# A change to a kernel

A Trainium2 kernel in raw Bass. Each change is traced through the code before it is run; then its result is given, and at the end why.

## The inputs

From the reference program:

~~~python
kernel_name = 'mk_gnn_resnorm_d4_gnn_r16_f1b5cd'
~~~

The reference program's inputs, by name, type and shape:

~~~text
x: float32 [6250, 160]
src: int32 [100000]
dst: int32 [100000]
edge_attr_16: float32 [100000, 16]
edge_attr_3: float32 [100000, 3]
edge_attr_4: float32 [100000, 4]
edge_attr_64: float32 [100000, 64]
node_vec1: float32 [6250, 1]
L0_gnn_gamma_s: float32 [64]
L0_gnn_beta_s: float32 [64]
L0_gnn_gamma_v: float32 [32]
L0_gnn_Ws_src: float32 [64, 64]
L0_gnn_Wv_src: float32 [32, 32]
L0_gnn_Ws_dst: float32 [64, 64]
L0_gnn_Wv_dst: float32 [32, 32]
L0_gnn_W_rbf: float32 [16, 224]
L0_gnn_W_alpha: float32 [96, 64]
L0_gnn_alpha_dot: float32 [1, 4, 16]
L0_gnn_Ws_val: float32 [96, 64]
L0_gnn_Wv_val: float32 [128, 32]
L0_gnn_Wg: float32 [64, 32]
L0_gnn_w2_ss: float32 [64]
L0_gnn_w2_sv: float32 [64]
L0_gnn_w2_vs: float32 [32]
L0_gnn_w2_vv0: float32 [32]
L0_gnn_w2_vv1: float32 [32]
L0_gnn_Ws_vlin: float32 [96, 64]
L0_gnn_Wv_vlin: float32 [128, 32]
L0_gnn_Wps: float32 [64, 64]
L0_gnn_Wpv: float32 [32, 32]
L1_gnn_W_skip0: float32 [64, 96]
L1_gnn_W_skip1: float32 [32, 32]
L1_gnn_W_nl0: float32 [64, 64]
L1_gnn_W_nl1: float32 [32, 32]
L1_gnn_W_fc1: float32 [64, 64]
L1_gnn_W_fc2: float32 [64, 224]
L1_gnn_W_out_s: float32 [96, 96]
L1_gnn_W_out_v: float32 [128, 32]
L2_gnn_Wfc1: float32 [16, 64]
L2_gnn_Wfc2: float32 [64, 192]
L2_gnn_Wsc0: float32 [64, 64]
L2_gnn_Wsc1: float32 [32, 32]
L2_gnn_Wl1_0: float32 [64, 64]
L2_gnn_Wl1_1: float32 [32, 32]
L2_gnn_Wl2_s: float32 [96, 64]
L2_gnn_Wl2_v: float32 [96, 32]
L2_gnn_Wa: float32 [96, 1]
L3_gnn_lin1_ws: float32 [64, 64]
L3_gnn_lin1_wv: float32 [32, 32]
L3_gnn_fc_w1: float32 [64, 64]
L3_gnn_fc_w2: float32 [64, 224]
L3_gnn_sc_ws: float32 [64, 96]
L3_gnn_sc_wv: float32 [32, 32]
L3_gnn_lin2_ws: float32 [96, 96]
L3_gnn_lin2_wv: float32 [128, 32]
~~~

## The kernel

This version passes the check below. Parts that the changes do not touch are left out, as marked.

~~~python
import concourse.bass as bass
from concourse import mybir
from contextlib import ExitStack
P = 128
G = 2
F = 160
CS, CV = 64, 32
EA16, EA64, EA3 = 10, 26, 90
RD, RS = EA3, 64 + 9
RH, TPW = 10, 544
NEG = 1.0e30
EPS = 1e-5
# ... lines 13 to 25 left out
    def at(self, k):
        return k + self.base
# ... lines 28 to 33 left out
def build(nc, ins, out, N, E, CH):
# ... lines 35 to 37 left out
    NB, NBX, T, NP = sizes(N, E, CH)
# ... lines 39 to 42 left out
    with ctx:
# ... lines 44 to 62 left out
        def mark(name, total):
            if name not in known:
                known[name] = Mark(sem(name))
            known[name].base += known[name].total
            known[name].total = total
            return known[name]
# ... lines 69 to 71 left out
                eng.sem_inc(s.h, 4 * s.per)
        QP = NP // 4
# ... lines 74 to 79 stand in the diff
        ACC = sb("ACC", [P, ACCW])
        node_a = sb("node_a", [P, NBX])
        ident = sb("ident", [P, P])
# ... lines 83 to 89 left out
        w_specs = {
            "rbf0": (32, 448), "alpha0": (96, 160), "val0": (P, 32), "svlin0": (96, 64), "vvlin0": (P, 32),
# ... lines 92 to 103 stand in the diff
        efr = sb("efr", [P, 4, G * 64])
        gat = sb("gat", [P, 4, G, F])
# ... lines 106 to 125 left out
        msg = sb("msg", [P, 2, G, F])
# ... lines 127 to 139 left out
        hw = sb("hw", [P, 2, G, 164])
        xT = mTb[:, :, 0:256]
        xnT = mTb[:, :, 256:512]
# ... lines 143 to 148 stand in the diff
        y_s = hw[:, :, 0, 0:160]
        sgm = th[:, :, 0, :]
# ... lines 151 to 158 left out
        wprep = sem("wprep")
# ... lines 160 to 204 left out
        def load(dst, src):
            loads.append((dst, src))
        A = ins
# ... lines 208 to 226 left out
        for h in range(4):
            k, r = h // 2, 40 * (h % 2)
            load(W["proj0"][r:r + 16, 160 * k:160 * k + 64], A["L0_gnn_Wps"][16 * h:16 * h + 16, :])
            for i in range(3):
                load(W["proj0"][r + 16 + 8 * i:r + 24 + 8 * i, 160 * k + 64 + 32 * i:160 * k + 96 + 32 * i],
# ... lines 232 to 234 left out
        for i in range(3):
            r, c = slice(i, 96, 3), slice(32 * i, 32 * i + 32)
            load(W["tv0"][r, 32 * i:32 * i + 32], A["L0_gnn_Wv_src"])
# ... lines 238 to 248 stand in the diff
        load(W["sc_s"][64:96, :], A["L0_gnn_w2_vv0"].rearrange("(c o) -> c o", o=1))
        load(W["sc_v"][0:64, :], A["L0_gnn_w2_sv"].rearrange("(c o) -> c o", o=1))
        load(W["sc_v"][64:96, :], A["L0_gnn_w2_vs"].rearrange("(c o) -> c o", o=1))
# ... lines 252 to 272 stand in the diff
            def _(sp):
                sp.wait_ge(setup_zero, 1)
                sp.dma_start(X[:, :, :], A["x"].rearrange("(b p) f -> p b f", p=P)).then_inc(x_in, 16)
# ... lines 276 to 284 left out
            def _(ve):
                for k in zeroed:
# ... lines 287 to 291 left out
                def scale(name, r0, r1, by):
                    nc.vector.tensor_scalar_mul(W[name][r0:r1, :], W[name][r0:r1, :], by).then_inc(wprep, 1)
                ve.wait_ge(weights_in, 16 * len(loads))
                scale("os1", 0, 96, 1 / 32)
                scale("ov1", 0, 64, R3 / 32)
                scale("ov1", 64, 96, 1 / 32)
# ... lines 298 to 312 stand in the diff
                scale("ov3", 96, 128, 128 ** -0.5 / 32 / R2)
                scale("sc_s", 64, 96, 1 / R3)
# ... lines 315 to 321 stand in the diff
                ve.wait_ge(wpe, 1)
                nc.vector.tensor_copy(W["svT"][:, :], BK[0][0:64, 0:96]).then_inc(wprep, 1)
                nc.vector.tensor_copy(W["ad"][:, :], BK[1][:, 0:64]).then_inc(wprep, 1)
                nc.vector.tensor_copy(node_a[:, :], BK[3][:, 0:NBX]).then_inc(wprep, 1)
                ve.wait_ge(wpe, 2)
                nc.vector.tensor_copy(W["alpha0"][:, 128:160], BK[2][0:96, 0:32]).then_inc(wprep, 1)
                ve.wait_ge(wprep, n + 6)
                scale("alpha0", 64, 96, 1 / R3)
            @block.gpsimd
            def _(po):
                nc.gpsimd.memset(ident[:, :], 0.0).then_inc(ramp_done, 1)
                nc.gpsimd.memset(tril[:, :], 1.0).then_inc(ramp_done, 1)
                po.wait_ge(ramp_done, 2)
                nc.gpsimd.affine_select(out=ident[:, :], in_=ident[:, :], compare_op=ALU.not_equal, fill=1.0,
# ... lines 336 to 345 left out
            def _(pe):
                pe.wait_ge(ramp_done, 7)
                pe.wait_ge(const_ready, 1)
                pe.wait_ge(weights_in, 16 * len(loads))
                pe.wait_ge(x_in, 32)
# ... lines 351 to 357 stand in the diff
        pads_marked = sem("pads_marked")
        zero_tile = sem("zero_tile")
# ... lines 360 to 378 left out
        def bucket_vector(ve, s):
# ... lines 380 to 402 left out
            nc.vector.tensor_tensor_scan(endp, prs, zrow[:, 0:NBX], 0.0, ALU.add, ALU.add).then_inc(off_step, 1)
# ... lines 404 to 406 left out
            nc.vector.tensor_scalar(offp, offp, float(G * P), -1.0, ALU.mult, ALU.add).then_inc(off_step, 1)
            ve.wait_ge(off_step, c + 8)
            nc.vector.tensor_tensor(offp, offp, BK[7][:, 64:64 + NBX], ALU.add).then_inc(off_step, 1)
# ... lines 410 to 427 left out
        def pair_table(ve, s):
            nc.vector.memset(blkacc[:, 0, :], 0.0).then_inc(tbl_step, 1)
            for b in range(NB):
                ve.wait_ge(tbl_step, s * (NB + 2) + b + 1)
                nc.vector.scalar_tensor_tensor(blkacc[:, (b + 1) % 2, :], jrow, endp[:, b:b + 1],
                                               blkacc[:, b % 2, :], ALU.is_ge, ALU.add).then_inc(tbl_step, 1)
# ... lines 434 to 437 left out
        def bucket_tensor(pe, s):
            def add(rows, **kw):
# ... lines 440 to 443 left out
            with pe.Fori(0, HB) as i:
                for u in range(2):
                    pe.wait_ge(picked[s].h, picked[s].done(i, u))
                    add(tmb[:, u, :], start=False, stop=False).then_inc(added[s].h, 1)
# ... lines 448 to 450 left out
            with pe.Fori(0, HB) as i:
                for u in range(2):
                    pe.wait_ge(shifted[s].h, shifted[s].done(i, u))
                    add(eqb[:, u, :], start=False, stop=False).then_inc(added2[s].h, 1)
            add(zrow, start=False, stop=True).then_inc(added2[s].h, 1)
# ... lines 456 to 487 left out
        def table_of(pM, xnT, n, half=0):
            ts, tv_ = W[f"ts{n}"], W[f"tv{n}"]
            nc.tensor.matmul(pM[:, 0:64], xnT[0:64, 0:128], ts[:, 64 * half:64 * half + 64], start=True, stop=True)
            return nc.tensor.matmul(pM[:, 64:160], xnT[0:96, 128:256], tv_[:, 96 * half:96 * half + 96],
                                    start=True, stop=True)
        def by_axis(a):
            return a.rearrange("p (c i) -> p i c", i=3)
# ... lines 495 to 508 left out
        def first_vector(ve):
            def stats(b):
                if b >= 2:
                    ve.wait_ge(first_gathered.h, first_gathered.at(b - 1))
                nc.vector.bn_stats(bn6[:, b % 2, :], X[:, b, 0:64]).then_inc(first_seen.h, 1)
# ... lines 514 to 543 left out
        def first_scalar(ac):
# ... lines 545 to 549 left out
            def copies(b):
# ... lines 551 to 556 left out
                nc.scalar.activation(xT[0:96, u, 128:256], first_pT[u][0:96, 128:256], ACT.Copy,
                                     scale=W["gam_v"][:, :]).then_inc(first_rowsT.h, 1)
            def rows_out(b):
                ac.wait_ge(first_made.h, first_made.at(b + 1))
                if b >= 4:
                    ac.wait_ge(first_stored[b % 4].h, first_stored[b % 4].at(16 * (b // 4)))
                nc.scalar.activation(tb[:, b % 4, :], first_pM[b % 2][:, 0:160], ACT.Copy).then_inc(first_tb_ready.h, 1)
                ac.wait_ge(first_tb_ready.h, first_tb_ready.at(b + 1))
                ac.dma_start(tables[0][b * P:b * P + P, :], tb[:, b % 4, :]).then_inc(first_stored[b % 4].h, 16)
# ... lines 566 to 583 left out
        def first_tensor(pe):
# ... lines 585 to 592 left out
            def make(b):
# ... lines 594 to 598 left out
                table_of(first_pD[b % 2], xT[:, b % 2], 0, 1).then_inc(first_made.h, 1)
# ... lines 600 to 608 left out
        with nc.Block() as block:
# ... lines 610 to 629 left out
            def _(ve):
# ... lines 631 to 637 left out
                nc.vector.reduce_sum(norms[:, 0, :], sq3, AX.X).then_inc(unit_step, 1)
# ... lines 639 to 679 left out
        def product_scalar(i, u, s, slot, L):
            t = tp[:, slot]
            for g in range(G):
                for k in range(3):
                    lo = 96 + L.vs * k
                    last = nc.scalar.activation(t[:, g, lo:lo + 64], s[:, g, :], ACT.Copy,
                                                scale=rec[:, u % 4, g, L.y + k:L.y + k + 1])
            return last
        def product_vector(ve, L, i, u, sv, w, y0, slot, pooled, part1, part2, sv_ready, axes_done):
            s, v = sv[:, :, 0:64], sv[:, :, 64:160].rearrange("p g (i c) -> p g i c", i=3)
            t = tp[:, slot]
            tv = t[:, :, 96:96 + 3 * L.vs].rearrange("p g (i f) -> p g i f", i=3)
# ... lines 692 to 747 left out
        def load_records(sp, L, i, u, done):
            lo, w = L.head
            sp.dma_start(rec[:, u, :, 0:w], L.records[i, u, :, :, lo:lo + w]).then_inc(done, 16)
            sp.dma_start(efr[:, u, 0:G * L.efw].rearrange("p (g f) -> p g f", g=G),
                         L.records[i, u, :, :, L.ef:L.ef + L.efw]).then_inc(done, 16)
        def edge_loop(L):
# ... lines 754 to 769 left out
            zeroed = mark("sums_zeroed", 2 + (L.n == 2))
            TW, VS = L.width, L.vs
# ... lines 772 to 783 left out
            with nc.Block() as block:
# ... lines 785 to 800 left out
                def _(po):
                    if L.n == 2:
                        nc.gpsimd.memset(tp[:, :, :, 64 + 384:64 + 385], 1.0).then_inc(zeroed.h, 1)
# ... lines 804 to 817 left out
                def _(ac):
                    def features(i, u):
                        ac.wait_ge(ef_t.h, ef_t.done(i, u))
                        nc.scalar.activation(efT[0:EW, u % 2, :], pE[0:EW, :], ACT.Copy).then_inc(ef_ready.h, 1)
                    def activated(i, u):
                        ac.wait_ge(hid.h, hid.done(i, u))
                        func, by = {1: (ACT.Relu, 1.0), 2: (ACT.Silu, 0.25), 3: (ACT.Silu, 0.125)}[L.n]
                        nc.scalar.activation(hT[:, u % 2, :], pH, func, scale=by).then_inc(hid_ready.h, 1)
                    def scaled(i, u):
                        ac.wait_ge(w_ready.h, w_ready.done(i, u))
                        for g in range(G):
                            c = slice(224 * g + 64, 224 * g + 160)
                            done = nc.scalar.activation(pW[u % 2][:, c], pW[u % 2][:, c], ACT.Copy,
                                                        scale=rec[:, u % 4, g, L.y0:L.y0 + 1])
                        done.then_inc(w_scaled.h, 1)
                    def axes(i, u):
                        ac.wait_ge(sv_ready.h, sv_ready.done(i, u))
                        t = tp[:, u % 2]
                        for g in range(G):
                            for k in range(3):
                                lo = 64 + 96 + VS * k
                                done = nc.scalar.activation(t[:, g, lo:lo + 64], t[:, g, 0:64], ACT.Copy,
                                                            scale=rec[:, u, g, L.y + k:L.y + k + 1])
# ... lines 841 to 859 left out
                def _(pe):
                    def transposed(i, u, first=False):
# ... lines 862 to 864 left out
                        nc.tensor.transpose(pE[0:EW, :], efr[:, u, 0:EW], ident[:, :]).then_inc(ef_t.h, 1)
# ... lines 866 to 903 left out
                def _(ve):
                    nc.vector.tensor_copy(ramp, iota1[:, :]).then_inc(zeroed.h, 1)
                    nc.vector.memset(ACC[:, 0:NBX * TW], 0.0).then_inc(zeroed.h, 1)
# ... lines 907 to 909 left out
                    def product(i, u, ahead):
                        t, w, row = tp[:, u % 2], w_of(u), gatx[:, u]
                        tv = t[:, :, 160:160 + 3 * VS].rearrange("p g (i f) -> p g i f", i=3)
# ... lines 913 to 951 left out
                    def keep(i, u, b):
# ... lines 953 to 955 left out
                        nc.vector.tensor_tensor(row, row, pS[u % 2][:, 0:TW], ALU.add).then_inc(kept.h, 1)
                    ve.wait_ge(zeroed.h, zeroed.at(2 + (L.n == 2)))
# ... lines 958 to 965 left out
                    for u in range(2, 4):
                        keep(QP - 1, u, block_of(QP - 1, u))
# ... lines 968 to 973 stand in the diff
            copied = mark("copied", NB)
# ... lines 975 to 981 stand in the diff
            GR = 7 if n in (1, 3) else 1
            NG = -(-NB // GR)
            D = 6 + GR
            rooted = mark("rooted", NG)
            inverted = mark("inverted", NG)
            normed = mark("normed", NB)
            rows_t = mark("rows_t", 0 if final else NB)
            rowsT = mark("rowsT", 0 if final else NB)
            made_t = mark("made_t", 0 if final else NB)
# ... lines 991 to 997 stand in the diff
            acc = ACC[:, 0:NBX * TW].rearrange("p (b f) -> p b f", b=NBX)
            with nc.Block() as block:
                @block.vector
                def _(ve):
                    if n == 0:
                        heads = ACC[:, 0:NB * 164].rearrange("p (k f) -> p k f", f=41)
                        nc.vector.tensor_scalar_add(den, heads[:, :, 40], 1e-16).then_inc(prepared.h, 1)
                        ve.wait_ge(prepared.h, prepared.at(1))
                        nc.vector.reciprocal(den, den).then_inc(prepared.h, 1)
                        ve.wait_ge(prepared.h, prepared.at(2))
                    if n == 2:
                        nc.vector.tensor_scalar_max(den[:, 0:NB], acc[:, 0:NB, 384], 1.0).then_inc(prepared.h, 1)
                        ve.wait_ge(prepared.h, prepared.at(1))
                        nc.vector.reciprocal(den[:, 0:NB], den[:, 0:NB]).then_inc(prepared.h, 1)
# ... lines 1012 to 1015 left out
                    if n == 3:
                        nc.vector.tensor_scalar_mul(half_a, node_a[:, 0:NB], 0.5).then_inc(prepared.h, 1)
                        ve.wait_ge(prepared.h, prepared.at(1))
                    def divide(b):
                        if b >= 2:
                            ve.wait_ge(turned.h, turned.at(b - 1))
                        nc.vector.tensor_tensor(msg[:, b % 2, 0, :].rearrange("p (h f) -> p h f", h=4),
                                                acc[:, b, :].rearrange("p (h f) -> p h f", h=4)[:, :, 0:40],
                                                den[:, 4 * b:4 * b + 4].unsqueeze(2).to_broadcast([P, 4, 40]),
                                                ALU.mult).then_inc(divided.h, 1)
                    def gate(b):
                        u = b % 2
                        o_, y = pO[u], msg[:, u, 1, :]
                        if b >= 2:
# ... lines 1030 to 1051 stand in the diff
                            ve.wait_ge(made.h, made.at(b + 1))
                            nc.vector.scalar_tensor_tensor(X[:, b, 0:64], X[:, b, 0:64], 2.0, pO[u][:, 0:64],
                                                           ALU.mult, ALU.add)
                            nc.vector.scalar_tensor_tensor(
                                by_axis(X[:, b, 64:160]), by_axis(X[:, b, 64:160]), 2.0,
# ... lines 1057 to 1067 stand in the diff
                    def stats(b):
                        ve.wait_ge(updated.h, updated.at(b + 1))
                        if b >= 2:
                            ve.wait_ge(gathered.h, gathered.at(b - 1))
                        nc.vector.bn_stats(bn6[:, b % 2, :], X[:, b, :]).then_inc(seen.h, 1)
# ... lines 1073 to 1077 left out
                        ve.wait_ge(rooted.h, rooted.at(j + 1))
                        nc.vector.reciprocal(r, r).then_inc(inverted.h, 1)
                    def norm(b):
# ... lines 1081 to 1089 stand in the diff
                            residual(k - 3)
                        if 0 <= k - 4 < NB:
                            stats(k - 4)
                        if 0 <= k - 5 < NB:
                            aggregate(k - 5)
                        if 0 <= k - 7 < NB and ((k - 6) % GR == 0 or k - 6 == NB):
# ... lines 1096 to 1101 stand in the diff
                        u = b % 2
                        if b >= 2:
                            pe.wait_ge(copied.h, copied.at(b - 1))
                        if n == 0:
                            pe.wait_ge(divided.h, divided.at(b + 1))
                            for k in range(2):
                                last = nc.tensor.transpose(pX_[u][0:80, 128 * k:128 * k + 128],
# ... lines 1109 to 1116 stand in the diff
                                                       ident[:, :])
                        last.then_inc(turned.h, 1)
                    def make(b):
                        u = b % 2
                        pe.wait_ge(copied.h, copied.at(b + 1))
                        if b >= 2:
                            pe.wait_ge(used.h, used.at(b - 1))
                        o_, x_, a_ = pO[u], xT[:, u], aT[:, u]
                        if n == 0:
                            for k in range(2):
                                last = nc.tensor.matmul(o_[:, 0:160], x_[0:80, 128 * k:128 * k + 128],
                                                        W["proj0"][:, 160 * k:160 * k + 160],
# ... lines 1129 to 1153 stand in the diff
                        if b >= 1:
                            pe.wait_ge(rowsT.h, rowsT.at(b))
                        nc.tensor.transpose(pT[0:96, 0:128], X[:, b, 0:96], ident[:, :])
                        nc.tensor.transpose(pT[0:96, 128:256], X[:, b, 64:160], ident[:, :])\
                            .then_inc(rows_t.h, 1)
                    def make_table(b):
# ... lines 1160 to 1166 stand in the diff
                        if k < NB:
                            turn(k)
                        if not final and 0 <= k - D - 3 < NB:
                            make_table(k - D - 3)
                        if not final and 0 <= k - D - 2 < NB:
                            turn_normed(k - D - 2)
# ... lines 1173 to 1185 stand in the diff
                        ac.wait_ge(turned.h, turned.at(b + 1))
                        if b >= 2:
                            ac.wait_ge(made.h, made.at(b - 1))
# ... lines 1189 to 1195 stand in the diff
                        ac.wait_ge(rows_t.h, rows_t.at(b + 1))
                        if b >= 2:
                            ac.wait_ge(made_t.h, made_t.at(b - 1))
                        nc.scalar.activation(xnT[0:96, u, :], pT[0:96, 0:256], ACT.Copy).then_inc(rowsT.h, 1)
                    def rows_out(b):
                        ac.wait_ge(made_t.h, made_t.at(b + 1))
# ... lines 1202 to 1216 stand in the diff
                            copies(k)
                        if not final and 0 <= k - D - 3 < NB:
                            rows_out(k - D - 3)
                        if not final and 0 <= k - D - 2 < NB:
                            copies_normed(k - D - 2)
# ... lines 1222 to 1230 stand in the diff
                                sp.dma_start(out[lo * P:full * P, :].rearrange("(b p) f -> p b f", p=P),
# ... lines 1232 to 1245 stand in the diff
            rec_in = [mark(f"rec_in{u}", 32 * QP) for u in range(4)]
            gat_in = [mark(f"gat_in{u}", 32 * QP) for u in range(4)]
# ... lines 1248 to 1312 left out
            with nc.Block() as block:
# ... lines 1314 to 1344 left out
                def _(po):
# ... lines 1346 to 1366 left out
                    def part(i, u, sv, ready, used, slot, pooled):
                        po.wait_ge(ready.h, ready.done(i, u))
                        po.sem_inc(pool_tick, 1)
                        po.wait_ge(used.h, used.free(i, u, 1))
# ... lines 1371 to 1387 left out
                def _(ac):
                    def copy_product(i, u, turned_, copied_, read, into):
                        ac.wait_ge(read.h, read.free(i, u, 1))
                        for g in range(G):
                            ac.wait_ge(turned_.h, turned_.done(i, u, g + 1))
                            nc.scalar.activation(into[:, g, :], pT[g][:, :], ACT.Copy).then_inc(copied_.h, 1)
                    def step(at):
# ... lines 1395 to 1397 left out
                        if a:
# ... lines 1399 to 1401 left out
                            nc.scalar.activation(ohT[:, a[1] % 4].rearrange("p g e -> p (g e)"), pE[:, 128:384],
                                                 ACT.Copy).then_inc(copied.h, 1)
# ... lines 1404 to 1431 left out
                        if b:
# ... lines 1433 to 1443 left out
                            nc.scalar.activation(th2[:, :, 64:96], th[:, s2, :, 64:96], ACT.Copy,
                                                 bias=0.5, scale=0.5).then_inc(squashed.h, 1)
                    pipeline(ac, step)
                @block.tensor
                def _(pe):
                    def product_turned(i, u, slot, ready, axes_, turned_, other_copied, other):
                        pe.wait_ge(axes_.h, axes_.done(i, u))
                        pe.wait_ge(ready.h, ready.done(i, u))
                        for g in range(G):
                            if other:
                                pe.wait_ge(other_copied.h, other_copied.done(*other, g + 1))
                            for k in range(4):
                                lo = product_columns(k)
# ... lines 1457 to 1514 left out
                            nc.tensor.matmul(pW[:, 0:448], efT[0:32, a[1] % 2, :], W["rbf0"][:, :],
                                             start=True, stop=True).then_inc(w_ready.h, 1)
# ... lines 1517 to 1532 left out
                def _(ve):
# ... lines 1534 to 1536 left out
                    def message(i, u):
                        ve.wait_ge(dst_ready.h, dst_ready.done(i, u))
                        ve.wait_ge(gat_in[u % 4].h, gat_in[u % 4].at((i + u // 4) * 32 + 32))
                        nc.vector.tensor_tensor(msg[:, u % 2], gat[:, u % 4], pB[:, 0:320].rearrange(
                            "p (g f) -> p g f", g=G), ALU.add).then_inc(msg_ready.h, 1)
# ... lines 1542 to 1556 left out
                    def gates(i, u):
                        for g in range(G):
                            last = nc.vector.tensor_tensor(
                                vsv[:, u % 2, g, 64:160].rearrange("p (i c) -> p i c", i=3),
                                pVv[:, g, 160:256].rearrange("p (i c) -> p i c", i=3),
                                th2[:, g, 64:96].unsqueeze(1).to_broadcast([P, 3, 32]), ALU.mult)
                        last.then_inc(gated.h, 1)
# ... lines 1564 to 1572 left out
                    def highest(i, u):
                        ve.wait_ge(xm_t.h, xm_t.done(i, u))
                        nc.vector.reduce_max(tm[:, :], pX[:, :].rearrange("p (h e) -> p h e", h=4),
                                             AX.X).then_inc(top.h, 1)
# ... lines 1577 to 1595 left out
                    def keep(i, u, block, d):
# ... lines 1597 to 1607 left out
                        nc.vector.tensor_tensor(row, row, pS, ALU.add).then_inc(kept.h, 1)
# ... lines 1609 to 1709 left out
~~~

## The check

Each version is built for the chip and then run in the instruction-level simulator with its race detector on. The run must end, and the outputs must be finite and agree with the reference within bounds. A version can fail by a data race, a semaphore race, a deadlock, NaN or inf, wrong values, a read of memory that it has not written, or a refusal by the build. The simulator fills memory that was never written with NaN and refuses most reads of bytes that still belong to an earlier tile. The race detector takes semaphore waits and drains, with what follows from them, as order. Queue order serves between TensorE's matmuls and transposes, except in the row-tile case below; on another engine it does not order a compute instruction's write after an earlier compute instruction's read, whatever the distance. It also counts as data races, when nothing orders them, two engines on one PSUM bank and 32-partition quadrant, reads included; two matmuls from different row tiles of one tiling mode into one bank and quadrant; and two Pool instructions in which different Q7 cores both read or both write the same 16 partitions, the cores being counted from each operand's start partition. A wait on an engine's compute instruction covers its earlier compute instructions. Most reads of SBUF or PSUM bytes last written under another tensor's name are refused, padding included.

## Change 1, to the kernel above

~~~diff
--- before.py
+++ after.py
@@ -74,6 +74,7 @@
         rec_dst = nc.dram_tensor("rec_dst", (NP * G * P, RD), fp32).ap()
         rec_src = nc.dram_tensor("rec_src", (NP * G * P, RS), fp32).ap()
         tables = [nc.dram_tensor(f"table{n}", (NB * P, 224 if n in (1, 3) else F), fp32).ap() for n in range(4)]
+        skips = [nc.dram_tensor(f"skip{n}", (NB * P, 192), fp32).ap() for n in range(4)]
         rec_dst_v = rec_dst.rearrange("(i u p g) r -> i u p g r", u=4, g=G, p=P)
         rec_src_v = rec_src.rearrange("(i u p g) r -> i u p g r", u=4, g=G, p=P)
         X = sb("X", [P, NBX, F])
@@ -92,12 +93,12 @@
             "proj0": (80, 320), "ts0": (64, 128), "tv0": (96, 192), "gam_s": (64, 1), "bet_s": (64, 1),
             "gam_v": (96, 1), "sc_s": (96, 1), "sc_v": (P, 1), "adr": (1, 64), "wg": (64, 32),
             "svT": (64, 96), "ad": (P, 64),
-            "fc1_1": (P, P), "fc2_1": (P, 448), "ts1": (64, 64), "tv1": (96, 96),
-            "xs1": (64, 96), "xv1": (96, 96), "os1": (96, 96), "ov1": (P, 32),
-            "fc1_2": (32, P), "fc2_2": (P, 448), "ts2": (64, 64), "tv2": (96, 96),
-            "xs2": (64, 64), "xv2": (96, 96), "os2": (96, 65), "ov2": (96, 32),
-            "fc1_3": (P, P), "fc2_3": (P, 448), "ts3": (64, 64), "tv3": (96, 96),
-            "xs3": (64, 96), "xv3": (96, 96), "os3": (96, 96), "ov3": (P, 32),
+            "fc1_1": (P, P), "fc2_1": (P, 448), "ts1": (64, 160), "tv1": (96, 192),
+            "os1": (96, 96), "ov1": (P, 32),
+            "fc1_2": (32, P), "fc2_2": (P, 448), "ts2": (64, 128), "tv2": (96, 192),
+            "os2": (96, 65), "ov2": (96, 32),
+            "fc1_3": (P, P), "fc2_3": (P, 448), "ts3": (64, 160), "tv3": (96, 192),
+            "os3": (96, 96), "ov3": (P, 32),
         }
         W = {k: sb("w_" + k, list(s)) for k, s in w_specs.items()}
         rec = sb("rec", [P, 4, G, RH])
@@ -143,6 +144,8 @@
         aT = mT
         tb = vsv.rearrange("p u g f -> p (u g) f")
         nrm = sb("nrm", [P, 2, 4])
+        pre = hw.rearrange("p u g f -> p (u g f)")[:, 0:384].rearrange("p (u f) -> p u f", u=2)
+        skip_rows = gat.rearrange("p u g f -> p (u g f)")[:, 0:768].rearrange("p (u f) -> p u f", u=4)
         den = efr.rearrange("p u f -> p (u f)")[:, 0:4 * NB]
         half_a = efr.rearrange("p u f -> p (u f)")[:, 4 * NB:5 * NB]
         eps = sb("eps", [P, 2])
@@ -238,11 +241,11 @@
             load(W["tv0"][r, 96 + 32 * i:128 + 32 * i], A["L0_gnn_Wv_dst"])
             load(W["gam_v"][r, :], A["L0_gnn_gamma_v"].rearrange("(c o) -> c o", o=1))
             load(W["tv1"][r, c], A["L1_gnn_W_nl1"])
-            load(W["xv1"][r, c], A["L1_gnn_W_skip1"])
+            load(W["tv1"][r, 96 + 32 * i:128 + 32 * i], A["L1_gnn_W_skip1"])
             load(W["tv2"][r, c], A["L2_gnn_Wl1_1"])
-            load(W["xv2"][r, c], A["L2_gnn_Wsc1"])
+            load(W["tv2"][r, 96 + 32 * i:128 + 32 * i], A["L2_gnn_Wsc1"])
             load(W["tv3"][r, c], A["L3_gnn_lin1_wv"])
-            load(W["xv3"][r, c], A["L3_gnn_sc_wv"])
+            load(W["tv3"][r, 96 + 32 * i:128 + 32 * i], A["L3_gnn_sc_wv"])
         load(W["gam_s"][:, :], A["L0_gnn_gamma_s"].rearrange("(c o) -> c o", o=1))
         load(W["bet_s"][:, :], A["L0_gnn_beta_s"].rearrange("(c o) -> c o", o=1))
         load(W["sc_s"][0:64, :], A["L0_gnn_w2_ss"].rearrange("(c o) -> c o", o=1))
@@ -252,21 +255,21 @@
         load(W["sc_v"][96:128, :], A["L0_gnn_w2_vv1"].rearrange("(c o) -> c o", o=1))
         load(W["adr"][:, :], A["L0_gnn_alpha_dot"].rearrange("o h d -> o (h d)"))
         load(W["wg"][:, :], A["L0_gnn_Wg"])
-        load(W["ts1"][:, :], A["L1_gnn_W_nl0"])
-        load(W["xs1"][:, :], A["L1_gnn_W_skip0"])
+        load(W["ts1"][:, 96:160], A["L1_gnn_W_nl0"])
+        load(W["ts1"][:, 0:96], A["L1_gnn_W_skip0"])
         load(W["os1"][:, :], A["L1_gnn_W_out_s"])
         load(W["ov1"][:, :], A["L1_gnn_W_out_v"])
-        load(W["ts2"][:, :], A["L2_gnn_Wl1_0"])
-        load(W["xs2"][:, :], A["L2_gnn_Wsc0"])
+        load(W["ts2"][:, 64:128], A["L2_gnn_Wl1_0"])
+        load(W["ts2"][:, 0:64], A["L2_gnn_Wsc0"])
         load(W["os2"][:, 1:65], A["L2_gnn_Wl2_s"])
         load(W["os2"][:, 0:1], A["L2_gnn_Wa"])
         load(W["ov2"][:, :], A["L2_gnn_Wl2_v"])
-        load(W["ts3"][:, :], A["L3_gnn_lin1_ws"])
-        load(W["xs3"][:, :], A["L3_gnn_sc_ws"])
+        load(W["ts3"][:, 96:160], A["L3_gnn_lin1_ws"])
+        load(W["ts3"][:, 0:96], A["L3_gnn_sc_ws"])
         load(W["os3"][:, :], A["L3_gnn_lin2_ws"])
         load(W["ov3"][:, :], A["L3_gnn_lin2_wv"])
-        zeroed = ["rbf0", "fc1_1", "fc2_1", "fc1_2", "fc2_2", "fc1_3", "fc2_3", "proj0", "tv0", "tv1", "xv1",
-                  "tv2", "xv2", "tv3", "xv3"]
+        zeroed = ["rbf0", "fc1_1", "fc2_1", "fc1_2", "fc2_2", "fc1_3", "fc2_3", "proj0", "tv0", "tv1",
+                  "tv2", "tv3"]
         NFILL = NP // ZP
         with nc.Block() as block:
             @block.sync
@@ -298,15 +301,11 @@
                 scale("ov1", 96, 128, R3 / R2 / 32)
                 scale("ts2", 0, 64, 1 / 8)
                 scale("tv2", 0, 96, 32 ** -0.5)
-                scale("xs2", 0, 64, 1 / 8)
-                scale("xv2", 0, 96, 32 ** -0.5)
                 scale("os2", 0, 64, 96 ** -0.5 / 8)
                 scale("os2", 64, 96, 96 ** -0.5 / 8 / R3)
                 scale("ov2", 0, 96, 96 ** -0.5 / 8)
                 scale("ts3", 0, 64, 1 / 8)
                 scale("tv3", 0, 96, 32 ** -0.5)
-                scale("xs3", 0, 64, 1 / 8)
-                scale("xv3", 0, 96, 32 ** -0.5)
                 scale("os3", 0, 64, 96 ** -0.5 / 32)
                 scale("os3", 64, 96, 96 ** -0.5 / 32 / R3)
                 scale("ov3", 0, 96, 128 ** -0.5 / 32)
@@ -315,7 +314,7 @@
                 scale("sc_v", 96, 128, 1 / R2)
                 scale("val0", 96, 128, 1 / R2)
                 scale("gam_v", 0, 96, CV ** 0.5)
-                n = 23
+                n = 19
                 ve.wait_ge(wprep, n)
                 nc.vector.tensor_scalar_mul(W["svlin0"][:, :], W["svlin0"][:, :], W["sc_s"][:, :]).then_inc(wprep, 1)
                 nc.vector.tensor_scalar_mul(W["vvlin0"][:, :], W["vvlin0"][:, :], W["sc_v"][:, :]).then_inc(wprep, 1)
@@ -351,7 +350,7 @@
                 nc.tensor.transpose(BK[3][:, 0:NBX], a_rows[:, :], ident[0:NBX, 0:NBX])
                 nc.tensor.transpose(BK[0][0:64, 0:96], W["alpha0"][:, 64:128], ident[0:96, 0:96])
                 nc.tensor.matmul(BK[1][:, 0:64], ones[0:1, :], W["adr"][:, :], start=True, stop=True).then_inc(wpe, 1)
-                pe.wait_ge(wprep, 27)
+                pe.wait_ge(wprep, 23)
                 nc.tensor.matmul(BK[2][0:96, 0:32], W["svT"][:, :], W["wg"][:, :], start=True, stop=True)\
                     .then_inc(wpe, 1)
         keys_split = sem("keys_split")
@@ -968,6 +967,7 @@
                     ve.wait_ge(kept.h, kept.done(QP - 1, 3))
         def node_pass(n):
             final = n == 3
+            gives, takes = n in (0, 2), n in (1, 3)
             prepared = mark("prepared", {0: 2, 2: 3, 3: 1}.get(n, 0))
             divided = mark("divided", NB if n == 0 else 0)
             turned = mark("turned", NB)
@@ -975,7 +975,7 @@
             made = mark("made", NB)
             gated = mark("gated_out", NB if n in (1, 3) else 0)
             alpha_made = mark("alpha_made", NB if n == 2 else 0)
-            y_made = mark("y_made", NB if n else 0)
+            y_made = mark("y_made", NB if takes else 0)
             updated = mark("updated", NB)
             seen = mark("seen", NB)
             gathered = mark("gathered", NB)
@@ -991,7 +991,13 @@
             tb_ready = mark("tb_ready", 0 if final else NB)
             PER = 32 if n in (0, 2) else 16
             stored = [mark(f"stored{u}", 0 if final else PER * len(range(u, NB, 4))) for u in range(4)]
-            used = updated if n == 0 else y_made
+            skip_in = [mark(f"skip_in{u}", 16 * len(range(u, NB, 4)) if takes else 0) for u in range(4)]
+            sk_ready = mark("sk_ready", NB if gives else 0)
+            sk_stored = [mark(f"sk_stored{u}", 16 * len(range(u, NB, 4)) if gives else 0) for u in range(4)]
+            joined_x = mark("joined_x", NB if n == 1 else 0)
+            pre_made = mark("pre_made", NB if takes else 0)
+            SW = 64 if n == 1 else 96
+            used = pre_made if takes else updated
             pX_, pA, pO = [BK[0], BK[1]], [BK[2], BK[3]], [BK[4], BK[5]]
             pT, pM = BK[6], BK[7]
             TW, VS = {0: (164, 0), 1: (480, 128), 2: (385, 96), 3: (480, 128)}[n]
@@ -1030,22 +1036,32 @@
                             ve.wait_ge(updated.h, updated.at(b - 1))
                         if n == 2:
                             ve.wait_ge(made.h, made.at(b + 1))
-                            nc.vector.tensor_scalar(nrm[:, u, 0:1], o_[:, 160:161], den[:, b:b + 1], den[:, b:b + 1],
+                            nc.vector.tensor_scalar(nrm[:, u, 0:1], o_[:, 0:1], den[:, b:b + 1], den[:, b:b + 1],
                                                     ALU.mult, ALU.mult).then_inc(alpha_made.h, 1)
-                            nc.vector.scalar_tensor_tensor(y, o_[:, 0:160], node_a[:, b:b + 1], X[:, b, :],
-                                                           ALU.mult, ALU.add)
-                            ve.wait_ge(alpha_made.h, alpha_made.at(b + 1))
-                            nc.vector.tensor_scalar(msg[:, u, 0, :], o_[:, 161:321], nrm[:, u, 0:1], None, ALU.mult)\
-                                .then_inc(y_made.h, 1)
                             return
                         ve.wait_ge(gated.h, gated.at(b + 1))
-                        nc.vector.scalar_tensor_tensor(y[:, 0:64], sgm[:, u, 0:64], 1.0, o_[:, 0:64],
+                        nc.vector.scalar_tensor_tensor(y[:, 0:64], sgm[:, u, 0:64], 1.0, pre[:, u, 0:64],
                                                        ALU.add, ALU.mult)
                         nc.vector.scalar_tensor_tensor(
-                            y[:, 64:160].rearrange("p (c i) -> p c i", i=3),
-                            sgm[:, u, 64:96].unsqueeze(2).to_broadcast([P, 32, 3]), 1.0,
-                            o_[:, 96:192].rearrange("p (c i) -> p c i", i=3), ALU.add, ALU.mult)\
+                            by_axis(y[:, 64:160]), sgm[:, u, 64:96].unsqueeze(1).to_broadcast([P, 3, 32]), 1.0,
+                            pre[:, u, 96:192].rearrange("p (i c) -> p i c", i=3), ALU.add, ALU.mult)\
                             .then_inc(y_made.h, 1)
+                    def preact(b):
+                        u = b % 2
+                        ve.wait_ge(made.h, made.at(b + 1))
+                        ve.wait_ge(skip_in[b % 4].h, skip_in[b % 4].at(16 * (b // 4) + 16))
+                        if b >= 2:
+                            ve.wait_ge(y_made.h, y_made.at(b - 1))
+                        nc.vector.tensor_tensor(pre[:, u, :], pO[u][:, 0:192], skip_rows[:, b % 4, :], ALU.add)\
+                            .then_inc(pre_made.h, 1)
+                    def add_skip(b):
+                        ve.wait_ge(made_t.h, made_t.at(b + 1))
+                        ve.wait_ge(tb_ready.h, tb_ready.at(b + 1))
+                        nc.vector.scalar_tensor_tensor(X[:, b, 0:64], pM[:, 0:64], node_a[:, b:b + 1], X[:, b, 0:64],
+                                                       ALU.mult, ALU.add)
+                        nc.vector.scalar_tensor_tensor(
+                            by_axis(X[:, b, 64:160]), pM[:, 224:320].rearrange("p (i c) -> p i c", i=3),
+                            node_a[:, b:b + 1], by_axis(X[:, b, 64:160]), ALU.mult, ALU.add).then_inc(joined_x.h, 1)
                     def residual(b):
                         u = b % 2
                         if n == 0:
@@ -1057,11 +1073,15 @@
                                 pO[u][:, 64:160].rearrange("p (i c) -> p i c", i=3), ALU.mult, ALU.add)\
                                 .then_inc(updated.h, 1)
                             return
-                        ve.wait_ge(y_made.h, y_made.at(b + 1))
                         if n == 2:
-                            nc.vector.tensor_tensor(X[:, b, :], msg[:, u, 1, :], msg[:, u, 0, :], ALU.add)\
-                                .then_inc(updated.h, 1)
+                            ve.wait_ge(alpha_made.h, alpha_made.at(b + 1))
+                            nc.vector.scalar_tensor_tensor(X[:, b, 0:64], pO[u][:, 1:65], nrm[:, u, 0:1], X[:, b, 0:64],
+                                                           ALU.mult, ALU.add)
+                            nc.vector.scalar_tensor_tensor(
+                                by_axis(X[:, b, 64:160]), pO[u][:, 65:161].rearrange("p (i c) -> p i c", i=3),
+                                nrm[:, u, 0:1], by_axis(X[:, b, 64:160]), ALU.mult, ALU.add).then_inc(updated.h, 1)
                         else:
+                            ve.wait_ge(y_made.h, y_made.at(b + 1))
                             by = half_a[:, b:b + 1] if n == 3 else 0.5
                             nc.vector.scalar_tensor_tensor(X[:, b, :], msg[:, u, 1, :], by, X[:, b, :],
                                                            ALU.mult, ALU.add).then_inc(updated.h, 1)
@@ -1081,9 +1101,11 @@
                         ve.wait_ge(inverted.h, inverted.at(b // GR + 1))
                         nc.vector.tensor_scalar(X[:, b, :], X[:, b, :], stat[:, b, 0:1], rstd[:, b:b + 1],
                                                 ALU.subtract, ALU.mult).then_inc(normed.h, 1)
-                    for k in range(NB + D + 1):
+                    for k in range(NB + D + 4):
                         if n == 0 and k < NB:
                             divide(k)
+                        if takes and 0 <= k - 1 < NB:
+                            preact(k - 1)
                         if n and 0 <= k - 2 < NB:
                             gate(k - 2)
                         if 0 <= k - 3 < NB:
@@ -1096,6 +1118,8 @@
                             invert((k - 7) // GR)
                         if 0 <= k - D - 1 < NB:
                             norm(k - D - 1)
+                        if n == 1 and 0 <= k - D - 4 < NB:
+                            add_skip(k - D - 4)
                 @block.tensor
                 def _(pe):
                     def turn(b):
@@ -1109,8 +1133,6 @@
                                                            msg[:, u, 0, 80 * k:80 * k + 80], ident[:, :])
                             last.then_inc(turned.h, 1)
                             return
-                        nc.tensor.transpose(pX_[u][0:96, 0:128], X[:, b, 0:96], ident[:, :])
-                        nc.tensor.transpose(pX_[u][0:96, 128:256], X[:, b, 64:160], ident[:, :])
                         for k in range(4):
                             lo = 0 if k == 0 else 96 + VS * (k - 1)
                             last = nc.tensor.transpose(pA[u][0:VS, 128 * k:128 * k + 128], acc[:, b, lo:lo + VS],
@@ -1129,25 +1151,13 @@
                                                         start=k == 0, stop=k == 1)
                             last.then_inc(made.h, 1)
                             return
-                        xs, xv, os_, ov = (W[k + str(n)] for k in ("xs", "xv", "os", "ov"))
-                        if n == 2:
-                            nc.tensor.matmul(o_[:, 0:64], x_[0:64, 0:128], xs[:, :], start=True, stop=True)
-                            nc.tensor.matmul(by_axis(o_[:, 64:160]), x_[0:96, 128:256], xv[:, :],
-                                             start=True, stop=True)
-                            nc.tensor.matmul(o_[:, 160:225], a_[0:96, 0:128], os_[:, :], start=True, stop=True)
-                            for k in range(3):
-                                last = nc.tensor.matmul(by_axis(o_[:, 225:321])[:, k, :],
-                                                        a_[0:96, 128 * k + 128:128 * k + 256], ov[:, :],
-                                                        start=True, stop=True)
-                        else:
-                            nc.tensor.matmul(o_[:, 0:96], x_[0:64, 0:128], xs[:, :], start=True, stop=False)
-                            nc.tensor.matmul(o_[:, 0:96], a_[0:96, 0:128], os_[:, :], start=False, stop=True)
-                            nc.tensor.matmul(by_axis(o_[:, 96:192]), x_[0:96, 128:256], xv[:, :],
-                                             start=True, stop=False)
-                            for k in range(3):
-                                last = nc.tensor.matmul(by_axis(o_[:, 96:192])[:, k, :],
-                                                        a_[:, 128 * k + 128:128 * k + 256], ov[:, :],
-                                                        start=False, stop=k == 2)
+                        os_, ov = W[f"os{n}"], W[f"ov{n}"]
+                        c = 65 if n == 2 else 96
+                        nc.tensor.matmul(o_[:, 0:c], a_[0:96, 0:128], os_[:, :], start=True, stop=True)
+                        for k in range(3):
+                            last = nc.tensor.matmul(o_[:, c + 32 * k:c + 32 * k + 32],
+                                                    a_[0:VS, 128 * k + 128:128 * k + 256], ov[:, :],
+                                                    start=True, stop=True)
                         last.then_inc(made.h, 1)
                     def turn_normed(b):
                         pe.wait_ge(normed.h, normed.at(b + 1))
@@ -1160,7 +1170,14 @@
                         pe.wait_ge(rowsT.h, rowsT.at(b + 1))
                         if b >= 1:
                             pe.wait_ge(tb_ready.h, tb_ready.at(b))
-                        table_of(pM, xnT[:, b % 2], n + 1).then_inc(made_t.h, 1)
+                        if b >= 1 and gives:
+                            pe.wait_ge(sk_ready.h, sk_ready.at(b))
+                        if b >= 1 and n == 1:
+                            pe.wait_ge(joined_x.h, joined_x.at(b))
+                        nc.tensor.matmul(pM[:, 0:SW + 64], xnT[0:64, b % 2, 0:128], W[f"ts{n + 1}"][:, :],
+                                         start=True, stop=True)
+                        nc.tensor.matmul(pM[:, SW + 64:SW + 256], xnT[0:96, b % 2, 128:256], W[f"tv{n + 1}"][:, :],
+                                         start=True, stop=True).then_inc(made_t.h, 1)
                     for k in range(NB + D + 4):
                         if 0 <= k - 1 < NB:
                             make(k - 1)
@@ -1173,13 +1190,13 @@
                 @block.scalar
                 def _(ac):
                     def gates(b):
-                        ac.wait_ge(made.h, made.at(b + 1))
+                        ac.wait_ge(pre_made.h, pre_made.at(b + 1))
                         if n == 3:
                             ac.wait_ge(prepared.h, prepared.at(1))
                         if b >= 2:
                             ac.wait_ge(y_made.h, y_made.at(b - 1))
                         by = half_a[:, b:b + 1] if n == 3 else 0.5
-                        nc.scalar.activation(sgm[:, b % 2, :], pO[b % 2][:, 0:96], ACT.Tanh, scale=by)\
+                        nc.scalar.activation(sgm[:, b % 2, :], pre[:, b % 2, 0:96], ACT.Tanh, scale=by)\
                             .then_inc(gated.h, 1)
                     def copies(b):
                         u = b % 2
@@ -1189,7 +1206,6 @@
                         if n == 0:
                             nc.scalar.activation(xT[0:80, u, :], pX_[u][0:80, 0:256], ACT.Copy).then_inc(copied.h, 1)
                         else:
-                            nc.scalar.activation(xT[0:96, u, :], pX_[u][0:96, 0:256], ACT.Copy)
                             nc.scalar.activation(aT[0:VS, u, :], pA[u][0:VS, :], ACT.Copy).then_inc(copied.h, 1)
                     def copies_normed(b):
                         u = b % 2
@@ -1202,15 +1218,21 @@
                         if b >= 4:
                             ac.wait_ge(stored[b % 4].h, stored[b % 4].at(PER * (b // 4)))
                         by = node_a[:, b:b + 1] if n else 1.0
-                        nc.scalar.activation(tb[:, b % 4, :], pM[:, 0:160], ACT.Copy, scale=by).then_inc(tb_ready.h, 1)
+                        nc.scalar.activation(tb[:, b % 4, :], pM[:, SW:SW + 160], ACT.Copy, scale=by).then_inc(tb_ready.h, 1)
+                        if gives:
+                            if b >= 4:
+                                ac.wait_ge(sk_stored[b % 4].h, sk_stored[b % 4].at(16 * (b // 4)))
+                            both = pM[:, 0:512].rearrange("p (j f) -> p j f", j=2)[:, :, 0:96]
+                            nc.scalar.activation(skip_rows[:, b % 4, :].rearrange("p (j f) -> p j f", j=2), both,
+                                                 ACT.Copy).then_inc(sk_ready.h, 1)
                     def root(j):
                         lo, hi = j * GR, min(j * GR + GR, NB)
                         ac.wait_ge(gathered.h, gathered.at(hi))
                         nc.scalar.activation(rstd[:, lo:hi], stat[:, lo:hi, 1], ACT.Sqrt, bias=eps[:, 0:1])\
                             .then_inc(rooted.h, 1)
                     for k in range(NB + D + 4):
-                        if n in (1, 3) and 0 <= k - 1 < NB:
-                            gates(k - 1)
+                        if takes and 0 <= k - 2 < NB:
+                            gates(k - 2)
                         if 0 <= k - 6 < NB and ((k - 5) % GR == 0 or k - 5 == NB):
                             root((k - 6) // GR)
                         if k < NB:
@@ -1222,9 +1244,16 @@
                 @block.sync
                 def _(sp):
                     start(sp)
+                    def skip_load(b):
+                        if b >= 4:
+                            sp.wait_ge(pre_made.h, pre_made.at(b - 3))
+                        sp.dma_start(skip_rows[:, b % 4, :], skips[n][b * P:b * P + P, :])\
+                            .then_inc(skip_in[b % 4].h, 16)
+                    if takes:
+                        for b in range(min(4, NB)):
+                            skip_load(b)
                     if final:
-                        for lo in range(0, NB, 7):
-                            hi = min(lo + 7, NB)
+                        def rows_out(lo, hi):
                             sp.wait_ge(normed.h, normed.at(hi))
                             full = min(hi, NB - 1)
                             if full > lo:
@@ -1232,14 +1261,30 @@
                                              X[:, lo:full, :]).then_inc(out_done, 16)
                             if hi == NB:
                                 sp.dma_start(out[(NB - 1) * P:N, :], X[0:LAST, NB - 1, :]).then_inc(out_done, 16)
+                        for b in range(4, NB + 14):
+                            if b < NB:
+                                skip_load(b)
+                            if b % 7 == 6 and b >= 20 and b - 14 <= NB:
+                                rows_out(b - 20, min(b - 13, NB))
+                        for lo in range((NB + 14 - 1 - 6) // 7 * 7 + 6 - 13, NB, 7):
+                            rows_out(lo, min(lo + 7, NB))
                         sp.wait_ge(out_done, 16 * (len(range(0, NB - 1, 7)) + 1))
                         return
                     for b in range(NB):
+                        if takes and 4 <= b < NB:
+                            skip_load(b)
                         sp.wait_ge(tb_ready.h, tb_ready.at(b + 1))
                         rows = tables[n + 1][b * P:b * P + P, :]
                         sp.dma_start(rows[:, 0:F], tb[:, b % 4, :]).then_inc(stored[b % 4].h, 16)
                         if PER == 32:
                             sp.dma_start(rows[:, F:F + 64], tb[:, b % 4, 64:128]).then_inc(stored[b % 4].h, 16)
+                        if gives:
+                            sp.wait_ge(sk_ready.h, sk_ready.at(b + 1))
+                            sp.dma_start(skips[n + 1][b * P:b * P + P, :], skip_rows[:, b % 4, :])\
+                                .then_inc(sk_stored[b % 4].h, 16)
+                    if gives:
+                        for u in range(4):
+                            sp.wait_ge(sk_stored[u].h, sk_stored[u].at(16 * len(range(u, NB, 4))))
                     for u in range(4):
                         sp.wait_ge(stored[u].h, stored[u].at(PER * len(range(u, NB, 4))))
         def layer0_edges(L):
~~~

### Trace

1. Diff in order.
- `skips`: four DRAM tensors of (NB*P, 192).
- `w_specs`: `xs*`/`xv*` go; `ts*`/`tv*` widen.
- Views: `pre` on `hw` columns 0:384; `skip_rows` on `gat` columns 0:768, four slots of 192.
- Loads and `zeroed`: skip weights move into the `ts`/`tv` columns. Four `scale` calls go; `n` 23→19; PE wait 27→23.
- `node_pass` marks: `y_made` becomes `takes` only. New are `skip_in`, `sk_ready`, `sk_stored`, `joined_x`, `pre_made`; `used` changes.
- Vector: `gate`, `preact`, `add_skip`, `residual`; loop to NB+D+4.
- Tensor: `turn` loses the X transposes; `make` is `a_` only; `make_table` fills pM with both products.
- Scalar: `gates` reads `pre` at k-2; `rows_out` also copies skips.
- Sync: `skip_load`, a lagged final loop, skip stores.

2. Weights and space. Removed columns: 96+96+64+96+96+96 = 544. Added: 96+96+64+96+96+96 = 544. SBUF growth is nil. Four scales are removed, so 23-4 = 19 and 27-4 = 23, and `n + 6` follows `n`. The number of `load` calls is unchanged. `ts2` and `tv2` carried the same factors as `xs2` and `xv2`, as did the layer 3 pairs, so scaling survives.

3. Does the pM layout agree? For n=0 and 2, SW=96: scalar skip is 0:96, table scalars 96:160, table vectors 160:256, vector skip 256:352. `pM[:, SW:SW + 160]` is 96:256. The `j=2` view takes 0:96 and 256:352. For n=1, SW=64: table 64:224 and skip 224:320, matching `add_skip`. Each matmul is at most 192 columns in one 2 KiB bank. The second `start=True` clears bits but not data, as the Trainium skill's PSUM page states, so the first result stands.

4. n=2 columns: c=65, so alpha is column 0, scalars are 1:65, vectors 65:161 axis-major. `gate` reads 0:1 and `residual` reads 1:65 and 65:161 after `alpha_made.at(b + 1)`. `make` reuses pO after `updated`, which is the last reader. The order holds.

5. Could DVE and ACT meet on pM in n=1? `add_skip` has `ve.wait_ge(tb_ready.h, tb_ready.at(b + 1))`, after ACT's only read for block b. The next write waits on `joined_x.at(b)`. The bank is handed over in turn: closed.

6. Is `pre` overwritten early? `preact(b)` waits `y_made.at(b - 1)`, so block b-2's gate is finished, and that gate waited on `gated`, ACT's read. For pO, `used = pre_made` covers its only reader. Closed.

7. Who writes the skip rows first? In pass 0, ACT writes `skip_rows`, increments `sk_ready`, and SP stores to `skips[n + 1]`. From b=4, ACT waits `sk_stored[b % 4].at(16 * (b // 4))`. SP waits for every store before leaving, so pass 1 reads filled DRAM rows. In pass 0, GR=1 and SP's stores need no later load, so that loop drains.

8. Does the SP queue in pass n=1 keep pace with `preact`? Before the loop, `for b in range(min(4, NB)): skip_load(b)` fills slots 0 to 3. Then:
 `for b in range(NB):`
 `if takes and 4 <= b < NB: skip_load(b)`
 `sp.wait_ge(tb_ready.h, tb_ready.at(b + 1))`.
At b=0 there is no new load and SP stops on `tb_ready.at(1)`. The load for block 4 is issued only at b=4, after `tb_ready.at(4)` has been met.

9. What does `tb_ready.at(1)` need? It needs `rows_out(0)`, hence `made_t.at(1)`, hence `rowsT`, `rows_t` and `normed.at(1)`. `norm(0)` waits `inverted.at(1)`. For n=1, GR=7. `invert(0)` waits `rooted.at(1)`, and `root(0)` waits `gathered.at(hi)` with hi = min(7, NB). With at least seven blocks, that needs aggregates of blocks 0 to 6, each behind `stats`, whose `updated` comes from `residual`, which waits `y_made`, behind `gate`, behind `gated`, behind `pre_made`. So blocks 4, 5 and 6 must pass `preact`.

10. Run DVE. Steps k=1 to 4 run `preact(0)` to `preact(3)` with the preloaded rows. Step k=5 runs `preact(4)`, which waits `skip_in[0].at(16 * 1 + 16)` = base+32. Only `skip_load(0)` has been issued, giving base+16. The second 16 comes from `skip_load(4)`, which stands on SP behind `tb_ready.at(1)`. DVE is an in-order queue stopped there, at most `updated` for early blocks is done, and `gathered` cannot reach 7. The cycle is: `preact(4)` → `skip_load(4)` → `tb_ready` → `norm(0)` → `gathered(7)` → `preact(4)`.

11. Does it depend on NB? With NB ≤ 4 nothing further is loaded. For NB=5 or 6, hi = NB still includes block 4, so the cycle closes for every NB ≥ 5. NB's value is in lines left out, but `GR = 7`, the `b >= 4` slot reuse and the final loop's 7-block groups with `b >= 20` all point above 4. `sem_inc` in `start` is bumped from the left-out list; nothing printed but `skip_load` adds to `skip_in`.

12. The final pass differs. Its loop issues `skip_load(b)` and calls `rows_out(b - 20, ...)` only at b ≥ 20, so loads 4 to 20 precede the first `normed` wait. A `skip_load(20)` needs `pre_made.at(17)`; DVE reaches that without any output store. No cycle is found there.

13. Forecast: pass 0, whose added accesses were ordered above, should run. Pass 1 should stop with DVE at `preact(4)` and SP at its first `tb_ready` wait, on every schedule with five or more blocks. No earlier race or refusal appears in the printed lines, so a hang is expected.

Verdict before the run: it deadlocks (chance of passing: 4 in 100).

### Result

The version deadlocked.

~~~text
DeadlockException: Deadlock detected!
simulate(): machine quiescent with 5 timeline(s) still parked — deadlock:
  Core 0: DVE waits for SP, SP waits for ACT, ACT waits for DVE.
  The program has branches, so an instruction said to be still to come may never run.
  Core 0: DVE is stuck at I-9217 (EventSemaphore, just before kernel.py:1055): skip_in0 (Sem220) is 16 and must be >= 32. SP I-11806 (DMACopy, kernel.py:1250) would add 16, but comes 4 instructions after I-11798, where SP is stuck; 24 more instructions would add to it.
  Core 0: SP is stuck at I-11798 (DMACopy, kernel.py:1278): tb_ready (Sem146) is 98 and must be >= 99. ACT I-11296 (Activation, kernel.py:1221) would add 1, but comes 48 instructions after I-11226, where ACT is stuck; 97 more instructions would add to it.
  Core 0: ACT is stuck at I-11226 (EventSemaphore, just before kernel.py:1199): pre_made (Sem230) is 4 and must be >= 5. DVE I-9218 (TensorTensor, kernel.py:1055) would add 1, but comes 1 instruction after I-9217, where DVE is stuck; 93 more instructions would add to it.
  Core 0: PE is stuck at I-10292 (EventSemaphore, just before kernel.py:1156): copied (Sem214) is 55 and must be >= 56. ACT I-11230 (Activation, kernel.py:1209) would add 1, but comes 3 instructions after I-11226, where ACT is stuck; 140 more instructions would add to it.
  ... the rest is left out
~~~

## Trying a fix

Step 10, on steps 8 and 9, found this: DVE's `skip_in0` at 16 of 32 is `preact(4)`, SP's `tb_ready` at 98 of 99 is its first store wait, and ACT's `pre_made` at 4 of 5 is `gates(4)`. Loads must lead stores.

~~~diff
--- before.py
+++ after.py
@@ -1271,7 +1271,9 @@
                         sp.wait_ge(out_done, 16 * (len(range(0, NB - 1, 7)) + 1))
                         return
-                    for b in range(NB):
-                        if takes and 4 <= b < NB:
-                            skip_load(b)
+                    for b in range(-D, NB):
+                        if takes and b + D + 4 < NB:
+                            skip_load(b + D + 4)
+                        if b < 0:
+                            continue
                         sp.wait_ge(tb_ready.h, tb_ready.at(b + 1))
                         rows = tables[n + 1][b * P:b * P + P, :]
~~~

With D = 13, loads through b + 17 precede store b. `tb_ready.at(b + 1)` needs at most `preact(b + 15)`, through `joined_x.at(b)`; `skip_load(b + 17)` needs only `preact(b + 13)`, which store b does not gate. Load counts and slot waits stay unchanged. The final pass already leads by enough. Passes 1 to 3 have not completed, so a race or wrong value there is the remaining risk. Chance of passing: 85 in 100.

The patched version passed the check.

The run confirms that the patch cures the fault: all passes end and the values agree, though the patched version was not run on a chip. No overlap is given up, because `tb_ready.at(b + 1)` already stands behind `preact(b + 13)`, whose `pre_made` SP now awaits first. Passes that only give skips gain idle build-time trips, which issue nothing. The final pass's loop already runs ahead and needs no mending.

## Why change 1 failed

The deciding rule comes from the code: an engine's stream stops at an unmet wait, so nothing queued behind it can meet that wait. The message shows it. Before the change SP only stored table rows in pass n=1, and the skip product came from `X` through PE and ACT, so DVE needed no load from SP. A chip would hang too, since the waits are in the program; not run.

The trace in hindsight. The forecast was right. Steps 8 to 10 decided it. Step 10 follows the ring through `gathered`; ACT is in fact parked six loop trips earlier, in `gates(4)` at k = 6, ahead of `root(0)` at k = 12 on its queue, which is consistent. Step 11 left NB open: `pre_made` counts 4 + 1 + 93 = 98, two passes of 49, so NB is 49. Step 12's clearing of the final pass is supported by the patched version passing with that loop unchanged. The left-out list in `start`, also raised in step 11, adds nothing to `skip_in0` before the stop.

To carry over. When a prefetch shares one engine's queue with stores of later results, count for each store how many blocks the consumer must finish before that store's wait is met, and compare that with the loads issued before it.
